# PSUM re-budgeting in the DLRM tower: single gram buffer, third staging bank, separate bank for layers 2 and 3, and re-ordered tile loop

A Trainium2 kernel in raw Bass, reviewed for correctness before it was run.

## The reference

~~~python
import numpy as np
import jax
import jax.numpy as jnp
def _softmax(x, axis=-1):
    return jax.nn.softmax(x, axis=axis)
def _gelu(x):
    return jax.nn.gelu(x, approximate=True)
def _silu(x):
    return jax.nn.silu(x)
def _sigmoid(x):
    return jax.nn.sigmoid(x)
def _layernorm(x, axis=-1, eps=1e-05):
    m = jnp.mean(x, axis=axis, keepdims=True)
    v = jnp.var(x, axis=axis, keepdims=True)
    return (x - m) / jnp.sqrt(v + eps)
def _scatter_add(tgt, idx, src, axis=0):
    return tgt.at[idx].add(src)
def _segment_sum(src, seg, n):
    return jax.ops.segment_sum(src, seg, n)
kernel_name = 'mk_dlrm_tower_d1_rec_r8_8aba16'
def setup_inputs(seed: int=0):
    np.random.seed(seed)
    _w = jnp.asarray
    def _rec_inputs():
        import jax
        import jax.numpy as jnp
        _tk = jax.random.key(seed)
        ids = jnp.stack([jax.random.randint(jax.random.fold_in(_tk, 200 + f), (512,), 0, v, jnp.int32) for f, v in enumerate([125000, 12500, 1250, 1000, 1000, 12500, 1250, 12500, 1250, 12500, 1250, 1000, 1000, 12500, 1250, 12500, 1000, 1000, 1250, 1000, 1000, 1250, 12500, 1000, 12500, 1000])], axis=1)
        tbl_0 = 0.05 * jax.random.normal(jax.random.fold_in(_tk, 500 + 0), (125000, 128), jnp.float32)
        tbl_1 = 0.05 * jax.random.normal(jax.random.fold_in(_tk, 500 + 1), (12500, 128), jnp.float32)
        tbl_2 = 0.05 * jax.random.normal(jax.random.fold_in(_tk, 500 + 2), (1250, 128), jnp.float32)
        tbl_3 = 0.05 * jax.random.normal(jax.random.fold_in(_tk, 500 + 3), (1000, 128), jnp.float32)
        tbl_4 = 0.05 * jax.random.normal(jax.random.fold_in(_tk, 500 + 4), (1000, 128), jnp.float32)
        tbl_5 = 0.05 * jax.random.normal(jax.random.fold_in(_tk, 500 + 5), (12500, 128), jnp.float32)
        tbl_6 = 0.05 * jax.random.normal(jax.random.fold_in(_tk, 500 + 6), (1250, 128), jnp.float32)
        tbl_7 = 0.05 * jax.random.normal(jax.random.fold_in(_tk, 500 + 7), (12500, 128), jnp.float32)
        tbl_8 = 0.05 * jax.random.normal(jax.random.fold_in(_tk, 500 + 8), (1250, 128), jnp.float32)
        tbl_9 = 0.05 * jax.random.normal(jax.random.fold_in(_tk, 500 + 9), (12500, 128), jnp.float32)
        tbl_10 = 0.05 * jax.random.normal(jax.random.fold_in(_tk, 500 + 10), (1250, 128), jnp.float32)
        tbl_11 = 0.05 * jax.random.normal(jax.random.fold_in(_tk, 500 + 11), (1000, 128), jnp.float32)
        tbl_12 = 0.05 * jax.random.normal(jax.random.fold_in(_tk, 500 + 12), (1000, 128), jnp.float32)
        tbl_13 = 0.05 * jax.random.normal(jax.random.fold_in(_tk, 500 + 13), (12500, 128), jnp.float32)
        tbl_14 = 0.05 * jax.random.normal(jax.random.fold_in(_tk, 500 + 14), (1250, 128), jnp.float32)
        tbl_15 = 0.05 * jax.random.normal(jax.random.fold_in(_tk, 500 + 15), (12500, 128), jnp.float32)
        tbl_16 = 0.05 * jax.random.normal(jax.random.fold_in(_tk, 500 + 16), (1000, 128), jnp.float32)
        tbl_17 = 0.05 * jax.random.normal(jax.random.fold_in(_tk, 500 + 17), (1000, 128), jnp.float32)
        tbl_18 = 0.05 * jax.random.normal(jax.random.fold_in(_tk, 500 + 18), (1250, 128), jnp.float32)
        tbl_19 = 0.05 * jax.random.normal(jax.random.fold_in(_tk, 500 + 19), (1000, 128), jnp.float32)
        tbl_20 = 0.05 * jax.random.normal(jax.random.fold_in(_tk, 500 + 20), (1000, 128), jnp.float32)
        tbl_21 = 0.05 * jax.random.normal(jax.random.fold_in(_tk, 500 + 21), (1250, 128), jnp.float32)
        tbl_22 = 0.05 * jax.random.normal(jax.random.fold_in(_tk, 500 + 22), (12500, 128), jnp.float32)
        tbl_23 = 0.05 * jax.random.normal(jax.random.fold_in(_tk, 500 + 23), (1000, 128), jnp.float32)
        tbl_24 = 0.05 * jax.random.normal(jax.random.fold_in(_tk, 500 + 24), (12500, 128), jnp.float32)
        tbl_25 = 0.05 * jax.random.normal(jax.random.fold_in(_tk, 500 + 25), (1000, 128), jnp.float32)
        _rk = jax.random.fold_in(_tk, 7)
        r_dense_features = -0.000520686 + 1.00062 * jax.random.normal(jax.random.fold_in(_rk, 101), (512, 128), jnp.float32)
        W_top1 = 0.0405887 * jax.random.normal(jax.random.fold_in(_tk, 801), (607, 512), jnp.float32)
        W_top2 = 0.0441942 * jax.random.normal(jax.random.fold_in(_tk, 802), (512, 256), jnp.float32)
        W_top3 = 0.0625 * jax.random.normal(jax.random.fold_in(_tk, 803), (256, 1), jnp.float32)
        b_top1 = jnp.zeros((512,), jnp.float32)
        b_top2 = jnp.zeros((256,), jnp.float32)
        return (r_dense_features, ids, tbl_0, tbl_1, tbl_2, tbl_3, tbl_4, tbl_5, tbl_6, tbl_7, tbl_8, tbl_9, tbl_10, tbl_11, tbl_12, tbl_13, tbl_14, tbl_15, tbl_16, tbl_17, tbl_18, tbl_19, tbl_20, tbl_21, tbl_22, tbl_23, tbl_24, tbl_25, W_top1, b_top1, W_top2, b_top2, W_top3)
    r_dense_features, ids, tbl_0, tbl_1, tbl_2, tbl_3, tbl_4, tbl_5, tbl_6, tbl_7, tbl_8, tbl_9, tbl_10, tbl_11, tbl_12, tbl_13, tbl_14, tbl_15, tbl_16, tbl_17, tbl_18, tbl_19, tbl_20, tbl_21, tbl_22, tbl_23, tbl_24, tbl_25, W_top1, b_top1, W_top2, b_top2, W_top3 = _rec_inputs()
    def _L0_rec_setup():
        import jax, jax.numpy as jnp
        import numpy as np
        F = 26
        B, D = (2048, 128)
        _IU0, _IU1 = np.triu_indices(F + 1, k=1)
        _IU0 = jnp.asarray(_IU0)
        _IU1 = jnp.asarray(_IU1)
        key = jax.random.key(seed)
        k1, k2 = jax.random.split(key)
        dense_features = jax.random.normal(k1, (B, D), dtype=jnp.float32)
        sparse_features = jax.random.normal(k2, (B, F, D), dtype=jnp.float32)
        return {'dense_features': dense_features, 'sparse_features': sparse_features}
    _L0_rec_all = _L0_rec_setup()
    _L0_rec_in = {k: v for k, v in _L0_rec_all.items() if k in ()}
    del _L0_rec_all
    return {'r_dense_features': r_dense_features, 'ids': ids, 'tbl_0': tbl_0, 'tbl_1': tbl_1, 'tbl_2': tbl_2, 'tbl_3': tbl_3, 'tbl_4': tbl_4, 'tbl_5': tbl_5, 'tbl_6': tbl_6, 'tbl_7': tbl_7, 'tbl_8': tbl_8, 'tbl_9': tbl_9, 'tbl_10': tbl_10, 'tbl_11': tbl_11, 'tbl_12': tbl_12, 'tbl_13': tbl_13, 'tbl_14': tbl_14, 'tbl_15': tbl_15, 'tbl_16': tbl_16, 'tbl_17': tbl_17, 'tbl_18': tbl_18, 'tbl_19': tbl_19, 'tbl_20': tbl_20, 'tbl_21': tbl_21, 'tbl_22': tbl_22, 'tbl_23': tbl_23, 'tbl_24': tbl_24, 'tbl_25': tbl_25, 'W_top1': W_top1, 'b_top1': b_top1, 'W_top2': W_top2, 'b_top2': b_top2, 'W_top3': W_top3}
def reference(r_dense_features, ids, tbl_0, tbl_1, tbl_2, tbl_3, tbl_4, tbl_5, tbl_6, tbl_7, tbl_8, tbl_9, tbl_10, tbl_11, tbl_12, tbl_13, tbl_14, tbl_15, tbl_16, tbl_17, tbl_18, tbl_19, tbl_20, tbl_21, tbl_22, tbl_23, tbl_24, tbl_25, W_top1, b_top1, W_top2, b_top2, W_top3):
    import jax
    import jax.numpy as jnp
    def _L0_rec_ref(dense_features, sparse_features):
        import jax, jax.numpy as jnp
        import numpy as np
        F = 26
        B, D = (2048, 128)
        _IU0, _IU1 = np.triu_indices(F + 1, k=1)
        _IU0 = jnp.asarray(_IU0)
        _IU1 = jnp.asarray(_IU1)
        combined = jnp.concatenate([dense_features[:, None, :], sparse_features], axis=1)
        interactions = jnp.einsum('bfd,bgd->bfg', combined, combined)
        interactions_flat = interactions[:, _IU0, _IU1]
        return jnp.concatenate([dense_features, interactions_flat], axis=1)
    e = jnp.stack([tbl_0[ids[:, 0]], tbl_1[ids[:, 1]], tbl_2[ids[:, 2]], tbl_3[ids[:, 3]], tbl_4[ids[:, 4]], tbl_5[ids[:, 5]], tbl_6[ids[:, 6]], tbl_7[ids[:, 7]], tbl_8[ids[:, 8]], tbl_9[ids[:, 9]], tbl_10[ids[:, 10]], tbl_11[ids[:, 11]], tbl_12[ids[:, 12]], tbl_13[ids[:, 13]], tbl_14[ids[:, 14]], tbl_15[ids[:, 15]], tbl_16[ids[:, 16]], tbl_17[ids[:, 17]], tbl_18[ids[:, 18]], tbl_19[ids[:, 19]], tbl_20[ids[:, 20]], tbl_21[ids[:, 21]], tbl_22[ids[:, 22]], tbl_23[ids[:, 23]], tbl_24[ids[:, 24]], tbl_25[ids[:, 25]]], axis=1)
    z = _L0_rec_ref(r_dense_features, e)
    z = z.reshape(z.shape[0], -1)
    h = jnp.concatenate([z, r_dense_features], axis=1)
    h = jnp.maximum(h @ W_top1 + b_top1, 0.0)
    h = jnp.maximum(h @ W_top2 + b_top2, 0.0)
    y = h @ W_top3
    return y
_drawn_inputs = setup_inputs
def setup_inputs(seed=0):
    import zlib
    import numpy as np
    out = dict(_drawn_inputs(seed))
    spreads = {'b_top1': (0.0, 0.1), 'b_top2': (0.0, 0.1)}
    factors = {}
    for name, (base, spread) in spreads.items():
        noise = np.random.default_rng([zlib.crc32(name.encode()), seed]).standard_normal(out[name].shape)
        drawn = base * np.exp(spread * noise) if base else spread * noise
        out[name] = jnp.asarray(drawn.astype(out[name].dtype))
    for name, factor in factors.items():
        out[name] = (out[name] * factor).astype(out[name].dtype)
    return out
~~~

## The kernel before

This version passed the check below.

~~~python
from contextlib import ExitStack
import concourse.bass as bass
from concourse import mybir
from concourse.alu_op_type import AluOpType as ALU
F32 = mybir.dt.float32
F32R = mybir.dt.float32r
I32 = mybir.dt.int32
ACT = mybir.ActivationFunctionType
P = 128
QUAD = 32
RING = 3
WARM_UP = 16
EXTRA_TURNS = 2
ACT_TILES = 1
class Plan:
    EARLY = 8
    LATE = ((2, 0), (2, 1))
    ROWS = 1000
    def __init__(self, table_rows, tiles):
        small = [f for f, rows in enumerate(table_rows) if rows == self.ROWS]
        self.by_product = small[:self.EARLY + len(self.LATE)]
        self.first = [0] * self.EARLY + [first for first, _ in self.LATE]
        assert len(self.by_product) == len(self.first)
        assert [p for _, p in self.LATE] == sorted(p for _, p in self.LATE)
        always = [f for f in range(len(table_rows)) if f not in self.by_product]
        n_by_first = sorted(range(len(self.first)), key=lambda n: -self.first[n])
        tables = always + [self.by_product[n] for n in n_by_first]
        self.slots = [0] + [1 + f for f in tables]
        self.slot = [1 + tables.index(f) for f in self.by_product]
        self.gathered = [tables[:len(always) + sum(first > t for first in self.first)] for t in range(tiles)]
        self.n = len(self.slots)
        self.steps = (self.n - 1) // 2
        assert self.n % 2 == 1
        self.per_block = next(f for f in range(self.n, 0, -1) if self.n % f == 0 and f * self.steps <= P)
        self.blocks = self.n // self.per_block
    def pair_row(self, f, g):
        a, b = sorted((self.slots[f], self.slots[g]))
        return P + a * self.n - a * (a + 1) // 2 + (b - a - 1)
def build_tower(nc, plan, dense_t, gather_ids, product_ids, tables, w_pairs, W_top1, W_top2,
                b1_cols, b2_cols, w3_cols, out):
    D, B = dense_t.shape
    N1, N2 = W_top2.shape
    NT = B // P
    NE, NP = plan.EARLY, len(plan.by_product)
    NG = [len(tables_of_tile) for tables_of_tile in plan.gathered]
    row_at = [sum(NG[:t]) for t in range(NT + 1)]
    NV = plan.n
    K, FB, NBLK = plan.steps, plan.per_block, plan.blocks
    PB = FB * K
    KR = next(k for k in range(P, 0, -1) if plan.ROWS % k == 0)
    KT = plan.ROWS // KR
    KV = KT - ACT_TILES
    PER_BANK = 512 // P
    cuts = [list(range(0, n, PER_BANK)) + [n] for n in NG]
    if cuts[-1][-1] - cuts[-1][-2] > 1:
        cuts[-1].insert(-1, NG[-1] - 1)
    NB = [len(c) - 1 for c in cuts]
    C1, C2 = N1 // P, N2 // P
    HALF = QUAD // 2
    assert ACT_TILES >= 1 and D == P and NV <= QUAD and KT * KR == plan.ROWS and HALF * NV <= 512 and C1 == 4
    assert plan.per_block - 1 + K < NV
    assert NT % 2 == 0 and NT >= 4
    turns = [[("turn", t, k) for k in range(NB[t])] for t in range(NT)]
    early = []
    ahead = [item for tile in turns for item in tile][:NB[0] + EXTRA_TURNS]
    for n in range(NE):
        early.append(("lookup", n))
        if n >= 1 and ahead:
            early.append(ahead.pop(0))
    early += ahead
    late = [[NE + x for x, (_, phase) in enumerate(plan.LATE) if phase == t] for t in range(NT)]
    def steps(t):
        left = [item for item in turns[t + 1] if item not in early] if t + 1 < NT else []
        made = [("lookup", n) for n in late[t]]
        before, until = (3, 4) if t == 0 else (1, 3)
        return left[:before], [("pairs", t, 0), ("pairs", t, 1)] + left[before:until], made + left[until:]
    order = list(early)
    for t in range(NT):
        for part in steps(t):
            order += part
    banks = [m % 4 if m < len(early) else m % 2 for m in range(len(order))]
    emptied = [max([x for x in range(m) if banks[x] == banks[m]], default=-1) + 1 for m in range(len(order))]
    def looked_up(n):
        return order.index(("lookup", n)) + 1
    def vectors(t):
        needed = [("turn", t, NB[t] - 1)] + [("lookup", n) for n in range(NP) if plan.first[n] <= t]
        return max(order.index(item) for item in needed) + 1
    def paired(t, part):
        return order.index(("pairs", t, part)) + 1
    parts = [range(0, 1), range(1, NBLK)]
    with ExitStack() as ctx:
        def sb(name, shape, dt=F32):
            return ctx.enter_context(nc.sbuf_tensor(name, shape, dt))
        def ps(name, shape):
            return ctx.enter_context(nc.psum_tensor(name, shape, F32))
        def sem(name):
            return ctx.enter_context(nc.semaphore(name))
        ids_g = sb("ids_g", [P, row_at[NT]], I32)
        ids_p = sb("ids_p", [KR, RING, B], I32)
        raw = sb("raw", [KR, RING, KT * D])
        high = sb("high", [KR, RING, KT * D], F32R)
        low = sb("low", [KR, RING, KT * D], F32R)
        onehot = sb("onehot", [KR, 2 * KT, B], F32R)
        row_int = sb("row_int", [P, KT], I32)
        row_no = sb("row_no", [P, KT])
        minus_row_no = sb("minus_row_no", [P, KT])
        distance = sb("distance", [KR, B])
        ident = sb("ident", [P, P])
        rows = sb("rows", [P, row_at[NT], D])
        dense = sb("dense", [D, B])
        vecs = sb("vecs", [D, B, NV])
        grid = sb("grid", [P, 2, NV + K, QUAD])
        packed = sb("packed", [P, 2, NBLK * PB])
        pairs = sb("pairs", [PB, 2, NBLK, P])
        wp = sb("wp", [PB, NBLK, N1])
        wd_ab = sb("wd_ab", [D, 2, N1])
        w2 = sb("w2", [P, C1, N2])
        w3 = sb("w3", [P, C2])
        b1 = sb("b1", [P, C1])
        b2 = sb("b2", [P, C2])
        h1 = sb("h1", [P, 2, C1, P])
        h2 = sb("h2", [P, 2, C2, P])
        y = sb("y", [1, B])
        turned = [ps(f"turned{k}", [P, 512]) for k in range(2)]
        gram = [ps(f"gram{k}", [P, 2, 512]) for k in range(2)]
        topA = ps("topA", [P, 512])
        topB = ps("topB", [P, 512])
        bank = [(turned + [topA, topB])[k] for k in banks]
        ids_g_in = sem("ids_g_in")
        table_in = [sem(f"table_in{n}") for n in range(NP)]
        dense_in = sem("dense_in")
        wp_in = sem("wp_in")
        wd_in = sem("wd_in")
        small_in = sem("small_in")
        rows_in = [[sem(f"rows_in{t}_{k}") for k in range(NB[t])] for t in range(NT)]
        out_done = sem("out_done")
        ident_zeroed = sem("ident_zeroed")
        gram_zeroed = sem("gram_zeroed")
        ident_ready = sem("ident_ready")
        iota_done = sem("iota_done")
        row_no_ready = sem("row_no_ready")
        high_ready = sem("high_ready")
        low_ready = sem("low_ready")
        onehot_dve = sem("onehot_dve")
        onehot_act = sem("onehot_act")
        distance_ready = sem("distance_ready")
        hot_used = sem("hot_used")
        bank_full = sem("bank_full")
        bank_copied = sem("bank_copied")
        dense_ready = sem("dense_ready")
        gram_ready = sem("gram_ready")
        grid_turned = sem("grid_turned")
        grid_ready = sem("grid_ready")
        packed_ready = sem("packed_ready")
        l1a = sem("l1a")
        l1b = sem("l1b")
        h1a_ready = sem("h1a_ready")
        h1b_ready = sem("h1b_ready")
        l2_done = sem("l2_done")
        h2_ready = sem("h2_ready")
        l3_done = sem("l3_done")
        y_ready = sem("y_ready")
        block = ctx.enter_context(nc.Block())
        @block.sync
        def _(sp):
            def table(n):
                if n >= RING:
                    sp.wait_ge(low_ready, n - RING + 1)
                    sp.wait_ge(onehot_dve, (n - RING + 1) * KV)
                    sp.wait_ge(onehot_act, (n - RING + 1) * ACT_TILES)
                sp.dma_start(raw[:, n % RING, :], tables[plan.by_product[n]].rearrange(
                    "(p k) d -> p (k d)", k=KT)).then_inc(table_in[n], 16)
                sp.dma_start(ids_p[:, n % RING, :], product_ids[n:n + 1, :].to_broadcast([KR, B])).then_inc(table_in[n], 16)
            def load_weights():
                sp.dma_start(wp[:, :, :], w_pairs).then_inc(wp_in, 16)
                sp.dma_start(w2[:, :, :], W_top2.rearrange("(c p) n -> p c n", p=P)).then_inc(small_in, 16)
                sp.dma_start(w3[:, :], w3_cols).then_inc(small_in, 16)
                sp.dma_start(b1[:, :], b1_cols).then_inc(small_in, 16)
                sp.dma_start(b2[:, :], b2_cols).then_inc(small_in, 16)
            sp.dma_start(ids_g[:, :], gather_ids).then_inc(ids_g_in, 16)
            for n in range(NE):
                table(n)
            sp.dma_start(dense[:, :], dense_t).then_inc(dense_in, 16)
            sp.dma_start(wd_ab[:, 0, :], W_top1[0:D, :]).then_inc(wd_in, 16)
            sp.dma_start(wd_ab[:, 1, :], W_top1[W_top1.shape[0] - D:, :]).then_inc(wd_in, 16)
            load_weights()
            for n in range(NE, NP):
                table(n)
            sp.wait_ge(y_ready, NT - 1)
            sp.dma_start(out, y[:, :]).then_inc(out_done, 16)
            sp.wait_ge(out_done, 16)
        @block.gpsimd
        def _(pool):
            pool.iota(row_int[:, :], pattern=[[1, KT]], base=0, channel_multiplier=KT).then_inc(iota_done, 1)
            pool.memset(ident[:, :], 0.0).then_inc(ident_zeroed, 1)
            pool.wait_ge(ident_zeroed, 1)
            pool.affine_select(out=ident[:, :], in_=ident[:, :], compare_op=ALU.not_equal, fill=1.0, base=0,
                               pattern=[[-1, P]], channel_multiplier=1).then_inc(ident_ready, 1)
            pool.wait_ge(ids_g_in, 16)
            for t in range(NT):
                for k in range(NB[t]):
                    for s in range(cuts[t][k], cuts[t][k + 1]):
                        at = row_at[t] + s
                        pool.indirect_dma_start(
                            rows[:, at, :], None, tables[plan.gathered[t][s]],
                            bass.IndirectOffsetOnAxis(ap=ids_g[:, at:at + 1], axis=0),
                        ).then_inc(rows_in[t][k], 16)
        @block.scalar
        def _(act):
            def split_high(n):
                act.wait_ge(table_in[n], 32)
                if n >= RING:
                    act.wait_ge(bank_full, looked_up(n - RING))
                act.activation(high[:, n % RING, :], raw[:, n % RING, :], ACT.Copy).then_inc(high_ready, 1)
            def compare(n):
                first = P * plan.first[n]
                if n >= 2:
                    act.wait_ge(bank_full, looked_up(n - 2))
                for x in range(ACT_TILES):
                    made = n * ACT_TILES + x
                    k = KV + x
                    if made:
                        act.wait_ge(onehot_act, made)
                    act.activation(distance[:, first:B], ids_p[:, n % RING, first:B], ACT.Abs,
                                   bias=minus_row_no[0:KR, k:k + 1]).then_inc(distance_ready, 1)
                    act.wait_ge(distance_ready, made + 1)
                    act.activation(onehot[:, (n % 2) * KT + k, first:B], distance[:, first:B], ACT.Relu,
                                   bias=1.0, scale=-1.0).then_inc(onehot_act, 1)
            copied = [0]
            def copy_bank(item):
                m = copied[0]
                copied[0] += 1
                act.wait_ge(bank_full, m + 1)
                if item[0] == "lookup":
                    first = P * plan.first[item[1]]
                    dst, src = vecs[:, first:B, plan.slot[item[1]]], bank[m][:, first:B]
                elif item[0] == "pairs":
                    _, t, part = item
                    ks = parts[part]
                    if t >= 2 and part == 0:
                        act.wait_ge(l1b, t - 1)
                    dst = pairs[:, t % 2, ks.start:ks.stop, :]
                    src = bank[m][0:PB, 0:len(ks) * P].rearrange("p (k b) -> p k b", b=P)
                else:
                    _, t, k = item
                    s, n = cuts[t][k], cuts[t][k + 1] - cuts[t][k]
                    dst = vecs[:, t * P:(t + 1) * P, 1 + s:1 + s + n].rearrange("d b s -> d s b")
                    src = bank[m][:, 0:n * P].rearrange("d (s b) -> d s b", s=n)
                act.activation(dst, src, ACT.Copy).then_inc(bank_copied, 1)
            def relu1(t):
                if t == 0:
                    act.wait_ge(small_in, 64)
                act.wait_ge(l1a, t + 1)
                if t >= 2:
                    act.wait_ge(l2_done, t - 1)
                for c in (0, 1):
                    act.activation(h1[:, t % 2, c, :], topA[:, c * P:(c + 1) * P], ACT.Relu,
                                   bias=b1[:, c:c + 1]).then_inc(h1a_ready, 1)
            def relu2(t):
                act.wait_ge(l2_done, t + 1)
                if t >= 2:
                    act.wait_ge(l3_done, t - 1)
                for c in range(C2):
                    act.activation(h2[:, t % 2, c, :], topA[:, 256 + c * P:256 + (c + 1) * P], ACT.Relu,
                                   bias=b2[:, c:c + 1]).then_inc(h2_ready, 1)
            split_high(0)
            act.wait_ge(row_no_ready, 2)
            compare(0)
            split_high(1)
            compare(1)
            for item in early:
                copy_bank(item)
                if item[0] == "lookup" and item[1] + 2 < NE:
                    split_high(item[1] + 2)
                    compare(item[1] + 2)
            for n in late[0]:
                split_high(n)
                compare(n)
            for t in range(NT):
                before_pairs, before_layer1, after = steps(t)
                if t >= 1:
                    relu2(t - 1)
                for item in before_pairs + before_layer1:
                    copy_bank(item)
                relu1(t)
                for n in late[t + 1] if t + 1 < NT else []:
                    split_high(n)
                    compare(n)
                for item in after:
                    copy_bank(item)
            relu2(NT - 1)
        @block.vector
        def _(dve):
            for k in range(2):
                dve.memset(gram[k][:, :, :], 0.0).then_inc(gram_zeroed, 1)
            dve.wait_ge(iota_done, 1)
            dve.tensor_copy(row_no[:, :], row_int[:, :]).then_inc(row_no_ready, 1)
            dve.wait_ge(row_no_ready, 1)
            dve.tensor_scalar(minus_row_no[:, :], row_no[:, :], -1.0, None, ALU.mult).then_inc(row_no_ready, 1)
            def compare(n, k):
                if n >= 2:
                    dve.wait_ge(hot_used, (n - 2) * KV + k + 1)
                first = P * plan.first[n]
                dve.tensor_scalar(onehot[:, (n % 2) * KT + k, first:B], ids_p[:, n % RING, first:B], row_no[0:KR, k:k + 1], None,
                                  ALU.is_equal).then_inc(onehot_dve, 1)
            def prepare(n):
                dve.wait_ge(table_in[n], 32)
                compare(n, 0)
                dve.wait_ge(high_ready, n + 1)
                if n >= RING:
                    dve.wait_ge(bank_full, looked_up(n - RING))
                dve.tensor_tensor(low[:, n % RING, :], raw[:, n % RING, :], high[:, n % RING, :].bitcast(F32),
                                  ALU.subtract).then_inc(low_ready, 1)
                for k in range(1, KV):
                    compare(n, k)
            for n in range(NE):
                prepare(n)
            dve.wait_ge(dense_in, 16)
            dve.tensor_copy(vecs[:, :, 0], dense[:, :]).then_inc(dense_ready, 1)
            dve.wait_ge(wd_in, 32)
            dve.tensor_tensor(wd_ab[:, 0, :], wd_ab[:, 0, :], wd_ab[:, 1, :], ALU.add).then_inc(dense_ready, 1)
            def make_grid(t):
                dve.wait_ge(gram_ready, t + 1)
                if t >= 2:
                    dve.wait_ge(bank_full, paired(t - 2, 1))
                src = gram[t % 2][:, :, 0:HALF * NV].rearrange("f k (c g) -> f g k c", g=NV)
                dve.transpose(grid[:, t % 2, 0:NV, :].rearrange("b g (k c) -> b g k c", k=2), src)\
                   .then_inc(grid_turned, 1)
                dve.wait_ge(grid_turned, t + 1)
                pack(t, 0)
                dve.tensor_copy(grid[:, t % 2, NV:NV + K, NV - K:NV],
                                grid[:, t % 2, 0:K, NV - K:NV]).then_inc(grid_ready, 1)
                dve.wait_ge(grid_ready, t + 1)
                pack(t, 1)
            def pack(t, part):
                first, n = FB * parts[part].start, FB * len(parts[part])
                one = grid[:, t % 2, first + 1, first:first + 1]
                diagonals = bass.AP(tensor=one.tensor, offset=one.offset,
                                    ap=[list(one.ap[0]), [QUAD + 1, n], [QUAD, K]])
                dve.tensor_copy(packed[:, t % 2, first * K:(first + n) * K].rearrange("b (f k) -> b f k", k=K),
                                diagonals).then_inc(packed_ready, 1)
            def relu1(t):
                if t == 0:
                    dve.wait_ge(small_in, 64)
                dve.wait_ge(l1b, t + 1)
                if t >= 2:
                    dve.wait_ge(l2_done, t - 1)
                for c in (2, 3):
                    dve.tensor_scalar(h1[:, t % 2, c, :], topB[:, (c - 2) * P:(c - 1) * P], b1[:, c:c + 1], 0.0,
                                      ALU.add, ALU.max).then_inc(h1b_ready, 1)
            def copy_y(t, n):
                dve.wait_ge(l3_done, t + n)
                at = 256 + P * (t % 2)
                dve.tensor_copy(y[0:1, t * P:(t + n) * P], topB[0:1, at:at + n * P]).then_inc(y_ready, 1)
            for n in late[0]:
                prepare(n)
            for t in range(NT):
                if t >= 2:
                    copy_y(t - 2, 1)
                make_grid(t)
                relu1(t)
                for n in late[t + 1] if t + 1 < NT else []:
                    prepare(n)
            copy_y(NT - 2, 2)
        @block.tensor
        def _(pe):
            filled = [0]
            def fill_bank(item):
                m = filled[0]
                filled[0] += 1
                if emptied[m]:
                    pe.wait_ge(bank_copied, emptied[m])
                dst = bank[m]
                if item[0] == "lookup":
                    n = item[1]
                    cols = slice(P * plan.first[n], B)
                    for k in range(KT):
                        if k < KV:
                            pe.wait_ge(onehot_dve, n * KV + k + 1)
                        else:
                            pe.wait_ge(onehot_act, n * ACT_TILES + k - KV + 1)
                        if k == 0:
                            pe.wait_ge(high_ready, n + 1)
                        hot = onehot[:, (n % 2) * KT + k, cols]
                        pe.matmul(dst[:, cols], high[:, n % RING, k * D:(k + 1) * D], hot, start=(k == 0), stop=False)
                        if k == 0:
                            pe.wait_ge(low_ready, n + 1)
                        last = pe.matmul(dst[:, cols], low[:, n % RING, k * D:(k + 1) * D], hot, start=False,
                                         stop=(k == KT - 1))
                        if k < KV:
                            last.then_inc(hot_used, 1)
                elif item[0] == "pairs":
                    _, t, part = item
                    pe.wait_ge(packed_ready, 2 * t + part + 1)
                    for x, k in enumerate(parts[part]):
                        last = pe.transpose(dst[0:PB, x * P:(x + 1) * P], packed[:, t % 2, k * PB:(k + 1) * PB],
                                            ident[:, :])
                else:
                    _, t, k = item
                    s, n = cuts[t][k], cuts[t][k + 1] - cuts[t][k]
                    pe.wait_ge(rows_in[t][k], 16 * n)
                    for x in range(n):
                        last = pe.transpose(dst[:, x * P:(x + 1) * P], rows[:, row_at[t] + s + x, :], ident[:, :])
                last.then_inc(bank_full, 1)
            def make_gram(t):
                pe.wait_ge(bank_copied, vectors(t))
                if t == 0:
                    pe.wait_ge(dense_ready, 1)
                    pe.wait_ge(gram_zeroed, 2)
                if t >= 2:
                    pe.wait_ge(grid_turned, t - 1)
                for c in range(QUAD):
                    if c == HALF and t >= 2:
                        pe.wait_ge(h1b_ready, 2 * t)
                        layer3(t - 2)
                    for i in range(4):
                        b = t * P + QUAD * i + c
                        col = (c % HALF) * NV
                        last = pe.matmul(gram[t % 2][QUAD * i:QUAD * i + NV, c // HALF, col:col + NV],
                                         vecs[:, b, 0:NV], vecs[:, b, 0:NV], start=True, stop=True)
                last.then_inc(gram_ready, 1)
            def chunk(c):
                return (topA, topB)[c // 2][:, (c % 2) * P:(c % 2 + 1) * P]
            def layer1_dense(t):
                if t == 0:
                    pe.wait_ge(bank_copied, len(early))
                    pe.wait_ge(dense_ready, 2)
                else:
                    pe.wait_ge(h2_ready, C2 * t)
                    if t >= 2:
                        pe.wait_ge(y_ready, t - 1)
                for c in range(C1):
                    pe.matmul(chunk(c), wd_ab[:, 0, c * P:(c + 1) * P], dense[:, t * P:(t + 1) * P],
                              start=(c % 2 == 0), stop=False, skip_group_check=True)
            def layer1_pairs(t):
                if t == 0:
                    pe.wait_ge(wp_in, 16)
                pe.wait_ge(bank_copied, paired(t, 0))
                for c in range(C1):
                    pe.matmul(chunk(c), wp[:, 0, c * P:(c + 1) * P], pairs[:, t % 2, 0, :], start=False,
                              stop=False, skip_group_check=True)
                pe.wait_ge(bank_copied, paired(t, 1))
                for c in range(C1):
                    for k in parts[1]:
                        last = pe.matmul(chunk(c), wp[:, k, c * P:(c + 1) * P], pairs[:, t % 2, k, :], start=False,
                                         stop=(k == NBLK - 1), skip_group_check=True)
                    if c == 1:
                        last.then_inc(l1a, 1)
                last.then_inc(l1b, 1)
            def layer2(t):
                pe.wait_ge(h1a_ready, 2 * (t + 1))
                for c in range(C1):
                    if c == 2:
                        pe.wait_ge(h1b_ready, 2 * (t + 1))
                    for c2 in range(C2):
                        last = pe.matmul(topA[:, 256 + c2 * P:256 + (c2 + 1) * P], w2[:, c, c2 * P:(c2 + 1) * P],
                                         h1[:, t % 2, c, :], start=(c == 0 and c2 == 0), stop=(c == C1 - 1),
                                         skip_group_check=True)
                last.then_inc(l2_done, 1)
            def layer3(t):
                pe.wait_ge(h2_ready, C2 * (t + 1))
                for c in range(C2):
                    last = pe.matmul(topB[0:1, 256 + P * (t % 2):256 + P * (t % 2 + 1)], w3[:, c:c + 1], h2[:, t % 2, c, :], start=(c == 0),
                                     stop=(c == C2 - 1))
                last.then_inc(l3_done, 1)
            pe.wait_ge(ident_ready, 1)
            for _ in range(WARM_UP):
                pe.matmul(topB[:, 0:P], ident[:, :], ident[:, :], start=True, stop=True)
            for item in early:
                fill_bank(item)
            for t in range(NT):
                make_gram(t)
                if t == 0:
                    pe.wait_ge(small_in, 64)
                before_pairs, before_layer1, after = steps(t)
                if t == 0:
                    layer1_dense(t)
                else:
                    layer2(t - 1)
                for item in before_pairs:
                    fill_bank(item)
                for item in before_layer1:
                    fill_bank(item)
                    if t > 0 and item == ("pairs", t, 0):
                        layer1_dense(t)
                layer1_pairs(t)
                for item in after:
                    fill_bank(item)
            layer2(NT - 1)
            layer3(NT - 2)
            layer3(NT - 1)
def kernel(**inputs):
    import numpy as np
    import concourse.bacc as bacc
    from concourse.bass_utils import run_bass_kernel_spmd
    dense = np.asarray(inputs["r_dense_features"])
    ids = np.asarray(inputs["ids"])
    B, F = ids.shape
    tables = [np.ascontiguousarray(inputs[f"tbl_{f}"]) for f in range(F)]
    plan = Plan([t.shape[0] for t in tables], B // P)
    W_top1 = np.ascontiguousarray(inputs["W_top1"])
    C1, C2 = inputs["b_top1"].shape[0] // P, inputs["b_top2"].shape[0] // P
    order = [[plan.pair_row(f, (f + k) % plan.n) for f in range(plan.per_block * blk, plan.per_block * (blk + 1))
              for k in range(1, plan.steps + 1)] for blk in range(plan.blocks)]
    w_pairs = np.ascontiguousarray(np.stack([W_top1[rows] for rows in order], axis=1))
    by_tile = ids.reshape(B // P, P, F)
    arrays = {
        "dense_t": np.ascontiguousarray(dense.T),
        "gather_ids": np.concatenate([by_tile[t][:, plan.gathered[t]] for t in range(B // P)], axis=1),
        "product_ids": np.ascontiguousarray(ids.T[plan.by_product]),
        "w_pairs": w_pairs,
        "W_top1": W_top1,
        "W_top2": np.ascontiguousarray(inputs["W_top2"]),
        "b1_cols": np.ascontiguousarray(np.asarray(inputs["b_top1"]).reshape(C1, P).T),
        "b2_cols": np.ascontiguousarray(np.asarray(inputs["b_top2"]).reshape(C2, P).T),
        "w3_cols": np.ascontiguousarray(np.asarray(inputs["W_top3"]).reshape(C2, P).T),
    }
    arrays |= {f"tbl_{f}": t for f, t in enumerate(tables)}
    nc = bacc.Bacc("TRN2", target_bir_lowering=False, num_devices=1)
    ap = {n: nc.dram_tensor(n, a.shape, mybir.dt.from_np(a.dtype), kind="ExternalInput").ap()
          for n, a in arrays.items()}
    y = nc.dram_tensor("y_out", (B, 1), F32, kind="ExternalOutput").ap()
    build_tower(nc, plan, ap["dense_t"], ap["gather_ids"], ap["product_ids"],
                [ap[f"tbl_{f}"] for f in range(F)], ap["w_pairs"], ap["W_top1"], ap["W_top2"],
                ap["b1_cols"], ap["b2_cols"], ap["w3_cols"], y.rearrange("b o -> o b"))
    r = run_bass_kernel_spmd(nc, [arrays], core_ids=[0])
    return r.results[0]["y_out"]
~~~

## The change

The change gives up the second gram buffer and spends the two freed PSUM banks on a third staging bank and on `topC`, which holds the layer 2 output and the layer 3 row. With layer 1 alone in `topA` and `topB`, the dense half of layer 1 for the next tile can be issued at the end of the current tile, and ScalarE can evacuate the pair vectors before it runs the layer 2 ReLU. A `TURNS` table sets where the next tile's transposes fall among the pair transposes. The arithmetic is meant to stay the same.

~~~diff
--- before.py
+++ after.py
@@ -9,8 +9,9 @@
 P = 128
 QUAD = 32
 RING = 3
 WARM_UP = 16
+TURNS = ((0, 1, 1), (0, 1, 1))
 EXTRA_TURNS = 2
 ACT_TILES = 1
 class Plan:
     EARLY = 8
@@ -50,13 +51,15 @@
     KR = next(k for k in range(P, 0, -1) if plan.ROWS % k == 0)
     KT = plan.ROWS // KR
     KV = KT - ACT_TILES
     PER_BANK = 512 // P
+    BANKS = 3
     cuts = [list(range(0, n, PER_BANK)) + [n] for n in NG]
     if cuts[-1][-1] - cuts[-1][-2] > 1:
         cuts[-1].insert(-1, NG[-1] - 1)
     NB = [len(c) - 1 for c in cuts]
     C1, C2 = N1 // P, N2 // P
+    Y0 = C2 * P
     HALF = QUAD // 2
     assert ACT_TILES >= 1 and D == P and NV <= QUAD and KT * KR == plan.ROWS and HALF * NV <= 512 and C1 == 4
     assert plan.per_block - 1 + K < NV
     assert NT % 2 == 0 and NT >= 4
@@ -71,15 +74,15 @@
     late = [[NE + x for x, (_, phase) in enumerate(plan.LATE) if phase == t] for t in range(NT)]
     def steps(t):
         left = [item for item in turns[t + 1] if item not in early] if t + 1 < NT else []
         made = [("lookup", n) for n in late[t]]
-        before, until = (3, 4) if t == 0 else (1, 3)
-        return left[:before], [("pairs", t, 0), ("pairs", t, 1)] + left[before:until], made + left[until:]
+        a, b, c = TURNS[min(t, 1)]
+        return left[:a], [("pairs", t, 0)] + left[a:b] + [("pairs", t, 1)] + left[b:c], made + left[c:]
     order = list(early)
     for t in range(NT):
         for part in steps(t):
             order += part
-    banks = [m % 4 if m < len(early) else m % 2 for m in range(len(order))]
+    banks = [m % (BANKS + 3) if m < len(early) else m % BANKS for m in range(len(order))]
     emptied = [max([x for x in range(m) if banks[x] == banks[m]], default=-1) + 1 for m in range(len(order))]
     def looked_up(n):
         return order.index(("lookup", n)) + 1
     def vectors(t):
@@ -120,13 +123,14 @@
         b2 = sb("b2", [P, C2])
         h1 = sb("h1", [P, 2, C1, P])
         h2 = sb("h2", [P, 2, C2, P])
         y = sb("y", [1, B])
-        turned = [ps(f"turned{k}", [P, 512]) for k in range(2)]
-        gram = [ps(f"gram{k}", [P, 2, 512]) for k in range(2)]
+        turned = [ps(f"turned{k}", [P, 512]) for k in range(BANKS)]
+        gram = ps("gram", [P, 2, 512])
         topA = ps("topA", [P, 512])
         topB = ps("topB", [P, 512])
-        bank = [(turned + [topA, topB])[k] for k in banks]
+        topC = ps("topC", [P, 512])
+        bank = [(turned + [topA, topB, topC])[k] for k in banks]
         ids_g_in = sem("ids_g_in")
         table_in = [sem(f"table_in{n}") for n in range(NP)]
         dense_in = sem("dense_in")
         wp_in = sem("wp_in")
@@ -260,9 +264,9 @@
                 act.wait_ge(l2_done, t + 1)
                 if t >= 2:
                     act.wait_ge(l3_done, t - 1)
                 for c in range(C2):
-                    act.activation(h2[:, t % 2, c, :], topA[:, 256 + c * P:256 + (c + 1) * P], ACT.Relu,
+                    act.activation(h2[:, t % 2, c, :], topC[:, c * P:(c + 1) * P], ACT.Relu,
                                    bias=b2[:, c:c + 1]).then_inc(h2_ready, 1)
             split_high(0)
             act.wait_ge(row_no_ready, 2)
             compare(0)
@@ -277,12 +281,12 @@
                 split_high(n)
                 compare(n)
             for t in range(NT):
                 before_pairs, before_layer1, after = steps(t)
+                for item in before_pairs + before_layer1:
+                    copy_bank(item)
                 if t >= 1:
                     relu2(t - 1)
-                for item in before_pairs + before_layer1:
-                    copy_bank(item)
                 relu1(t)
                 for n in late[t + 1] if t + 1 < NT else []:
                     split_high(n)
                     compare(n)
@@ -290,10 +294,9 @@
                     copy_bank(item)
             relu2(NT - 1)
         @block.vector
         def _(dve):
-            for k in range(2):
-                dve.memset(gram[k][:, :, :], 0.0).then_inc(gram_zeroed, 1)
+            dve.memset(gram[:, :, :], 0.0).then_inc(gram_zeroed, 1)
             dve.wait_ge(iota_done, 1)
             dve.tensor_copy(row_no[:, :], row_int[:, :]).then_inc(row_no_ready, 1)
             dve.wait_ge(row_no_ready, 1)
             dve.tensor_scalar(minus_row_no[:, :], row_no[:, :], -1.0, None, ALU.mult).then_inc(row_no_ready, 1)
@@ -322,9 +325,9 @@
             def make_grid(t):
                 dve.wait_ge(gram_ready, t + 1)
                 if t >= 2:
                     dve.wait_ge(bank_full, paired(t - 2, 1))
-                src = gram[t % 2][:, :, 0:HALF * NV].rearrange("f k (c g) -> f g k c", g=NV)
+                src = gram[:, :, 0:HALF * NV].rearrange("f k (c g) -> f g k c", g=NV)
                 dve.transpose(grid[:, t % 2, 0:NV, :].rearrange("b g (k c) -> b g k c", k=2), src)\
                    .then_inc(grid_turned, 1)
                 dve.wait_ge(grid_turned, t + 1)
                 pack(t, 0)
@@ -349,10 +352,10 @@
                     dve.tensor_scalar(h1[:, t % 2, c, :], topB[:, (c - 2) * P:(c - 1) * P], b1[:, c:c + 1], 0.0,
                                       ALU.add, ALU.max).then_inc(h1b_ready, 1)
             def copy_y(t, n):
                 dve.wait_ge(l3_done, t + n)
-                at = 256 + P * (t % 2)
-                dve.tensor_copy(y[0:1, t * P:(t + n) * P], topB[0:1, at:at + n * P]).then_inc(y_ready, 1)
+                at = Y0 + P * (t % 2)
+                dve.tensor_copy(y[0:1, t * P:(t + n) * P], topC[0:1, at:at + n * P]).then_inc(y_ready, 1)
             for n in late[0]:
                 prepare(n)
             for t in range(NT):
                 if t >= 2:
@@ -405,19 +408,18 @@
             def make_gram(t):
                 pe.wait_ge(bank_copied, vectors(t))
                 if t == 0:
                     pe.wait_ge(dense_ready, 1)
-                    pe.wait_ge(gram_zeroed, 2)
-                if t >= 2:
-                    pe.wait_ge(grid_turned, t - 1)
+                    pe.wait_ge(gram_zeroed, 1)
+                else:
+                    pe.wait_ge(grid_turned, t)
                 for c in range(QUAD):
                     if c == HALF and t >= 2:
-                        pe.wait_ge(h1b_ready, 2 * t)
                         layer3(t - 2)
                     for i in range(4):
                         b = t * P + QUAD * i + c
                         col = (c % HALF) * NV
-                        last = pe.matmul(gram[t % 2][QUAD * i:QUAD * i + NV, c // HALF, col:col + NV],
+                        last = pe.matmul(gram[QUAD * i:QUAD * i + NV, c // HALF, col:col + NV],
                                          vecs[:, b, 0:NV], vecs[:, b, 0:NV], start=True, stop=True)
                 last.then_inc(gram_ready, 1)
             def chunk(c):
                 return (topA, topB)[c // 2][:, (c % 2) * P:(c % 2 + 1) * P]
@@ -425,11 +427,10 @@
                 if t == 0:
                     pe.wait_ge(bank_copied, len(early))
                     pe.wait_ge(dense_ready, 2)
                 else:
-                    pe.wait_ge(h2_ready, C2 * t)
-                    if t >= 2:
-                        pe.wait_ge(y_ready, t - 1)
+                    pe.wait_ge(h1a_ready, 2 * t)
+                    pe.wait_ge(h1b_ready, 2 * t)
                 for c in range(C1):
                     pe.matmul(chunk(c), wd_ab[:, 0, c * P:(c + 1) * P], dense[:, t * P:(t + 1) * P],
                               start=(c % 2 == 0), stop=False, skip_group_check=True)
             def layer1_pairs(t):
@@ -447,21 +448,25 @@
                     if c == 1:
                         last.then_inc(l1a, 1)
                 last.then_inc(l1b, 1)
             def layer2(t):
+                if t >= 1:
+                    pe.wait_ge(h2_ready, C2 * t)
+                    if min(t, NT - 2) >= 1:
+                        pe.wait_ge(y_ready, min(t, NT - 2))
                 pe.wait_ge(h1a_ready, 2 * (t + 1))
                 for c in range(C1):
                     if c == 2:
                         pe.wait_ge(h1b_ready, 2 * (t + 1))
                     for c2 in range(C2):
-                        last = pe.matmul(topA[:, 256 + c2 * P:256 + (c2 + 1) * P], w2[:, c, c2 * P:(c2 + 1) * P],
+                        last = pe.matmul(topC[:, c2 * P:(c2 + 1) * P], w2[:, c, c2 * P:(c2 + 1) * P],
                                          h1[:, t % 2, c, :], start=(c == 0 and c2 == 0), stop=(c == C1 - 1),
                                          skip_group_check=True)
                 last.then_inc(l2_done, 1)
             def layer3(t):
                 pe.wait_ge(h2_ready, C2 * (t + 1))
                 for c in range(C2):
-                    last = pe.matmul(topB[0:1, 256 + P * (t % 2):256 + P * (t % 2 + 1)], w3[:, c:c + 1], h2[:, t % 2, c, :], start=(c == 0),
+                    last = pe.matmul(topC[0:1, Y0 + P * (t % 2):Y0 + P * (t % 2 + 1)], w3[:, c:c + 1], h2[:, t % 2, c, :], start=(c == 0),
                                      stop=(c == C2 - 1))
                 last.then_inc(l3_done, 1)
             pe.wait_ge(ident_ready, 1)
             for _ in range(WARM_UP):
@@ -473,22 +478,20 @@
                 if t == 0:
                     pe.wait_ge(small_in, 64)
                 before_pairs, before_layer1, after = steps(t)
                 if t == 0:
-                    layer1_dense(t)
+                    layer1_dense(0)
                 else:
                     layer2(t - 1)
-                for item in before_pairs:
+                for item in before_pairs + before_layer1:
                     fill_bank(item)
-                for item in before_layer1:
-                    fill_bank(item)
-                    if t > 0 and item == ("pairs", t, 0):
-                        layer1_dense(t)
                 layer1_pairs(t)
                 for item in after:
                     fill_bank(item)
+                if t + 1 < NT:
+                    layer1_dense(t + 1)
+            layer3(NT - 2)
             layer2(NT - 1)
-            layer3(NT - 2)
             layer3(NT - 1)
 def kernel(**inputs):
     import numpy as np
     import concourse.bacc as bacc
~~~

## The check

The check is the build for the chip, then a run in the instruction-level simulator with its race detector on. The run must end, and the outputs must be finite and agree with the reference within bounds. The ways it can end:

A. it passes
B. a data race: two accesses to the same memory (SBUF, PSUM or DRAM) that nothing orders, a PSUM bank conflict among them
C. a semaphore race: a wait that different increments can meet, or an increment or clear that is not ordered with a wait and can change what the wait sees
D. deadlock or hang: instructions wait on each other for ever, whether the build finds the cycle, the simulator stops, or the run times out
E. NaN or inf turns up in an output or on the way
F. wrong values: finite, but they differ from the reference by more than the check allows
G. a read of memory that was never written or still holds another tile's data, or an access out of bounds
H. the build refuses the kernel: no space, an operand or instruction that the hardware rules do not allow, or a check of the builder such as low-precision accumulation
I. the chip stops the program with an error

## The review, before the run

**Sizes.** NT=4, NG=[18,18,16,16], NB=[5,5,4,5], KT=8, KV=7 and NBLK=3. `early` has 15 items and `order` has 37. `TURNS` (0,1,1) drops no item, and PE and ACT both walk `steps(t)` in `order`'s sequence. PSUM holds 3 staging banks, 2 for `gram` and 3 for `topA`, `topB`, `topC`: exactly 8.

**Staging banks.** Early items use `m % 6` and later ones `m % 3`. Items 15, 16 and 17 follow 12, 13 and 14 in their banks, and `emptied` finds this by search. ACT alone increments `bank_copied`, in order. The tightest later fills are item 27, which needs the copy of 24, and item 34, which needs the copy of 31. ACT makes both copies after `relu1(t)`, whose `l1a` PE has already raised.

**Single gram (least trusted).** One buffer now serves every tile. `make_gram(t)` waits `pe.wait_ge(grid_turned, t)`, so the transpose of tile t-1 has finished reading. `make_grid(t-1)` needs only `gram_ready` t and, from its third call, an old `bank_full`, so there is no cycle. The single memset meets `gram_zeroed` 1. Rows 27 to 31 of each quadrant stay zero because no matmul writes them.

**topC.** PE writes it in the order layer2(0), layer3(0), layer2(1), layer3(1), layer2(2), layer3(2), layer2(3), layer3(3).
- `relu2(t)` reads after `l2_done` t+1. `layer3(t)` waits `h2_ready` 2(t+1), so ACT is out before PE writes again.
- `copy_y(0)` and `copy_y(1)` read between layer3(t) and layer2(t+1), which waits `y_ready` 1 and 2.
- layer2(3) waits only `y_ready` 2 while layer3(2)'s row is still in the bank. That is safe: it writes columns 0..255, and per the Trainium skill's PSUM page a start flag clears bits and not data. The row sits at 256..383, layer3(3) adds 384..511, and `copy_y(2, 2)` reads both after `l3_done` 4.
- The ACT and DVE reads of this bank are ordered through `h2_ready`, PE and `l3_done` from `relu2(t)` to the `copy_y` of its tile, and through `y_ready`, PE and `l2_done` from `copy_y(0)` and `copy_y(1)` to the next `relu2`.
- Layer 3 and layer 2 groups never interleave on PE, so no start flag breaks an open sum.
- Early items 5 and 11 were copied out before `layer1_dense(0)`, which waits `bank_copied` 15.

**topA and topB.** Only layer 1 uses them after the early phase. `layer1_dense(t+1)` waits `h1a_ready` and `h1b_ready` at 2(t+1), so both readers of tile t have finished. Its open sum now spans gram, layer3 and layer2, all in other banks. Chunks 1 and 3 carry no start flag but follow the start of chunk 0 or 2 in their bank, so they overwrite. The `h1b_ready` wait removed from `make_gram` only guarded `topB`.

**Deadlock.** layer2(1) needs `copy_y(0)`. DVE reaches it after `relu1(1)`, whose `l1b` comes from PE trip 1, and layer3(0) precedes layer2(1) on PE. layer2(2) is the same a trip later. The moved `relu2(t-1)` follows the pair copies, and its `l2_done` t comes from `layer2(t-1)`, which PE issues before any fill of that trip. Lookup 9 needs DVE's `prepare(9)` after `relu1(0)` and ACT's `split_high(9)` after `relu1(0)`; both come before PE trip 1 fills it.

**SBUF reuse.**
- `h1` is guarded by `l2_done` t-1.
- `h2` is guarded by `l3_done` t-1.
- `pairs` is guarded by `l1b` t-1.
- `packed` and `grid` are guarded by `bank_full` at `paired(t-2, 1)`.
- `vecs` writes ahead go to other tiles, and `vectors(t)` gives 14, 21, 28 and 35.

**Semaphores.** Each compute semaphore in the changed code has one incrementing engine. `y_ready` ends at 3, which is what `sp.wait_ge(y_ready, NT - 1)` asks for.

**Numerics.** The terms and their order within each accumulation are unchanged.

A 91%, B 3%, C 1%, D 2%, E 0.5%, F 1%, G 0.5%, H 1%, I 0%.

Forecast: A

## The result

The version passed the check.

## An earlier try

An earlier version of this change failed with a data race:

~~~text
PsumBankConflict: PSUM bank conflict (core 0): Activation READ(topC) and the earlier PE WRITE(topC) both use PSUM bank 7, partitions 0-31, and nothing orders them: the earlier instruction is PE instruction #870 and engine Activation is only synchronized with PE instructions through #868. Two engines may not access one 2048-byte PSUM bank within the same 32-partition quadrant at the same time, reads included and whether or not their bytes overlap (here partitions 0-0 on PE and 0-127 on Activation): the bank is one single-ported RAM per partition and the hardware does not arbitrate. On trn2 the NEFF runs to completion and NRT reports TRAINIUM_NC_ERROR_TYPE_PSUM_COLLISION (NRT_EXEC_COMPLETED_WITH_ERR, code 1004), a colliding read can return corrupted data and a colliding Activation or DVE write is mostly dropped; measured for every pairing of a PE write, an Activation read or write and a DVE read or write in one block, clean across quadrants and across banks. Order the two with a semaphore wait, or put them on different banks. (neuron-cc's scheduler fences such pairs, in a pass concourse does not run; Tile serializes the accesses to each PSUM bank.)
[cut]
~~~

From that version to this one:

~~~diff
--- before.py
+++ after.py
@@ -489,8 +489,8 @@
                     fill_bank(item)
                 if t + 1 < NT:
                     layer1_dense(t + 1)
+            layer3(NT - 2)
             layer2(NT - 1)
-            layer3(NT - 2)
             layer3(NT - 1)
 def kernel(**inputs):
     import numpy as np
~~~

## Which parts matter

Each of these was run through the same check:

- the change without its part at lines 264 to 295 (from `act.activation(h2[:, t % 2, c, :], topA[:, 256 + c * P:256 + (c + 1) *`) of the kernel before: was refused by the build ("IndexError: too many indices for AP: access pattern is 2-dimensional, but 3 were indexed /   line 527, in kernel: build_tower(nc, plan, ap["dense_t"], ap["gather_ids"], ap["product_ids"], /   line 296, in build_tower: @block.vector")
- the change without its part at lines 326 to 414 (from `src = gram[t % 2][:, :, 0:HALF * NV].rearrange("f k (c g) -> f g k c",`) of the kernel before: was refused by the build ("IndexError: too many indices for AP: access pattern is 2-dimensional, but 3 were indexed /   line 527, in kernel: build_tower(nc, plan, ap["dense_t"], ap["gather_ids"], ap["product_ids"], /   line 296, in build_tower: @block.vector")
- the change without its part at lines 419 to 451 (from `last = pe.matmul(gram[t % 2][QUAD * i:QUAD * i + NV, c // HALF, col:co`) of the kernel before: was refused by the build ("IndexError: too many indices for AP: access pattern is 2-dimensional, but 3 were indexed /   line 523, in kernel: build_tower(nc, plan, ap["dense_t"], ap["gather_ids"], ap["product_ids"], /   line 368, in build_tower: @block.tensor")

## Why

**topC and the tail order.** The earlier try shows that the tail order decides. Its tail ran `layer2(NT - 1)`, `layer3(NT - 2)`, `layer3(NT - 1)`. PE issues 16 warm-up products, 160 for the lookups, 68 row transposes, 12 pair transposes, 512 gram products, 64 for layer 1, 32 for layer 2 and 8 for layer 3, 872 in all. Counted from 1, that tail puts layer2(3)'s last matmul at #868, layer3(2) at #869 and #870, and layer3(3) last. The message names #870 as the write and says Activation is synchronized only "through #868".

So `relu2(3)`, released by `act.wait_ge(l2_done, t + 1)`, could read bank 7 while layer3(2) wrote partition 0 of it. Columns 0..255 and 256..383 are disjoint, but a conflict counts by bank and 32-partition quadrant. The wait inside layer3(2) is `h2_ready` 6, which proves that `relu2(2)` has finished and says nothing about `relu2(3)`.

With `layer3(NT - 2)` first, PE order puts its write before layer2(3), and `l2_done` 4 covers it. Only that line differs between the two versions. Inside the loop the rule already held: `layer3(t - 2)` runs in `make_gram(t)`, ahead of `layer2(t - 1)`.

**The remaining topC pairs.**
- layer3(t) waits `h2_ready` 2(t+1), so `relu2(t)` has left the bank.
- layer2(1) and layer2(2) wait `y_ready` 1 and 2, so `copy_y(0)` and `copy_y(1)` have left it. A wait one lower would let layer 2 write beside the DVE read (not run).
- `copy_y(2, 2)` waits `l3_done` 4, which follows `h2_ready` 8, so `relu2(3)` is out as well.
- Layer3(2)'s row stays in columns 256..383 while layer2(3) starts its group. The Trainium skill's PSUM page says that a start flag clears written-bits and leaves data.

**Single gram.** `pe.wait_ge(grid_turned, t)` holds tile t's products until the transpose of tile t-1 is done. By reading, PE has this order already: its `("pairs", t - 1, 0)` fill comes before `make_gram(t)` and waits on `packed_ready`, which `pack(t - 1, 0)` raises after DVE's wait for `grid_turned` t. The new wait states the order directly; no run left it out alone.

**Layer 1 banks.** `layer1_dense(t + 1)` at the end of a trip waits `h1a_ready` and `h1b_ready` at 2(t+1), so both readers of `topA` and `topB` have finished. The sum stays open through gram, layer 3 and layer 2, all in other banks. Had layer 2 stayed in `topA`, its start flag would have cleared the open sum's bits (not run).

**Staging.** `order` has 37 items. The early ones rotate over six banks and the later ones over three. `emptied` searches the actual bank list, so the change of period is covered.

**What the evidence does not settle.** The three runs with a part left out all stopped in the build with "IndexError: too many indices for AP", because `gram` was a list in one place and a tensor in another. They show only that those parts go together. No run that got past the build removed a single wait, moved `relu2` back or varied `TURNS`. Nothing shown says whether the version is faster.

## On a chip

By the tool message, a conflict like the earlier one would let the program run to completion on trn2 with code 1004, and it gives the same trn2 rule for PSUM banks that this version now satisfies in the simulator. That layer3(2)'s row survives layer2(3)'s start flag rests on the PSUM page's statement for trn2 silicon. No chip run is shown, so results and timing there are open.

## The review in hindsight

The forecast was right. The step that decided it is the PE write order listed for `topC`, "layer3(2), layer2(3), layer3(3)", together with "`relu2(t)` reads after `l2_done` t+1": anything PE writes before layer2(3) is then covered.

One gap is real. "`layer3(t)` waits `h2_ready` 2(t+1), so ACT is out before PE writes again" pairs layer3(t) only with `relu2(t)`. The pair that failed in the earlier try is layer3(2) against `relu2(3)`, and that wait does not order it. The listed order closes it, but the review never says that the order at the tail is what does so. It looked at layer3(2)'s row for its data surviving layer2(3) and for the read by `copy_y(2, 2)`, not for its write meeting `relu2(3)`.

It also gave the least trust to the single gram buffer, where one wait on `grid_turned` settles the matter. The shared bank with three engines and a specially ordered tail was the delicate place.

## What to carry to other kernels

When several layers move into one PSUM bank, list every writer and reader of the bank across neighbouring trips, not only those of the same tile. Disjoint columns do not help when two engines meet in one bank and quadrant. A semaphore wait proves nothing about what the incrementing engine issues after the increment, so check separately the tail after the loop, where the order of calls can differ from the loop's; swapping two calls there was the whole difference between a bank conflict and a pass.
